# A change to a kernel

A Trainium2 kernel in Tile. Each change is traced through the code before it is run; then its result is given, and at the end why.

## The inputs

The reference program's inputs, by name, type and shape:

~~~text
L0_attn_x: float32 [32, 512, 256]
L0_attn_dn_g: float32 [256]
L0_attn_dn_b: float32 [256]
L0_attn_gates_w: float32 [256, 768]
L0_attn_gates_b: float32 [768]
L0_attn_lr_w: float32 [256, 1]
L0_attn_lr_b: float32 [1]
L0_attn_out_w: float32 [256, 256]
L0_attn_out_b: float32 [256]
L0_attn_mn_g: float32 [256]
L0_attn_mn_b: float32 [256]
L0_attn_w1: float32 [256, 256]
L0_attn_b1: float32 [256]
L0_attn_w2: float32 [256, 256]
L0_attn_b2: float32 [256]
L0_ffn_w_gate: int32 [768, 256]
L0_ffn_w_up: int32 [768, 256]
L0_ffn_w_down: int32 [256, 768]
~~~

## The kernel

This version passes the check below. Parts that the changes do not touch are left out, as marked.

~~~python
from contextlib import ExitStack
from itertools import chain
import concourse.bass as bass
import concourse.tile as tile
from concourse import mybir
from concourse.bass import ts
from concourse.masks import make_identity
from concourse._compat import with_exitstack
F32 = mybir.dt.float32
I32 = mybir.dt.int32
AF = mybir.ActivationFunctionType
ALU = mybir.AluOpType
AX = mybir.AxisListType
P = 128
B = 32
# ... lines 16 to 40 left out
):
    nc = tc.nc
    N, T, C = x.shape
    HID = w_gate.shape[0]
    NT = T // P
    NF = C // P
    NH = HID // P
    NB = P // B
    LEAD = 16
    NS = 2
    NORM, STORE, START, TURN, MIX, EARLY = 3, 8, 13, 15, 28, 56
# ... lines 52 to 58 stand in the diff
    half = const.tile([P, NS * NT], F32)
    nc.gpsimd.memset(half, 0.5)
    neghalf = const.tile([P, 2 * NT], F32)
    nc.gpsimd.memset(neghalf, -0.5)
    def zeros(shape, name):
# ... lines 64 to 66 left out
    NC = NS * NT
# ... lines 68 to 70 left out
    wk = ctx.enter_context(tc.tile_pool(name="wk", bufs=2))
    small = ctx.enter_context(tc.tile_pool(name="small", bufs=4))
    dram = ctx.enter_context(tc.tile_pool(name="dram", bufs=2, space=bass.MemoryType.DRAM))
    ps_a = ctx.enter_context(tc.tile_pool(name="ps_a", bufs=3, space=bass.MemoryType.PSUM))
    ps_x = ctx.enter_context(tc.tile_pool(name="ps_x", bufs=1, space=bass.MemoryType.PSUM))
    ps_f = ctx.enter_context(tc.tile_pool(name="ps_f", bufs=4, space=bass.MemoryType.PSUM))
    class Columns:
        def __init__(self, n):
            self.nq = P // (n * NT * NB)
            self.nc = B // self.nq
            self.unit = const.tile([P, self.nc, B], F32, name=f"unit{n}")
            first = wk.tile([B, self.nc, B], F32, tag="wl", name=f"first{n}", bufs=1)
            nc.gpsimd.memset(first, 0.0)
            nc.gpsimd.affine_select(
                out=first, in_=first, pattern=[[-1, self.nc], [1, B]],
                compare_op=ALU.not_equal, fill=1.0, base=0, channel_multiplier=-self.nc,
            )
            row = dram.tile([self.nq, self.nc, B], F32, name=f"row{n}")
            nc.gpsimd.dma_start(row, first[: self.nq])
            nc.gpsimd.dma_start(
                self.unit, row.unsqueeze(0).to_broadcast([P // self.nq, self.nq, self.nc, B])
# ... lines 92 to 96 left out
        return wk.tile([P, NT, C], F32, tag="a", name=name, bufs=6)
    def load_a(s):
        if s.a is None:
            s.a = big(f"a_{s.n}")
        load_x(s.n, s.a)
    sides = []
    class Side:
# ... lines 104 to 107 left out
        def run(self, cols):
            self.owed += cols * self.rate
            while self.owed > 0.0 and not self.over:
                w = next(self.gen, self)
                self.over = w is self
                self.owed -= 1.0 if w is None or self.over else w
        def finish(self):
            for _ in self.gen:
                pass
            self.over = True
            if self in sides:
                sides.remove(self)
# ... lines 120 to 130 left out
    GC = 3 * C + 1
    LAST = P - 1
    CUTS = [(C, 2 * C), (0, C), (2 * C, GC)]
    wa = const.tile([P, NF, C], F32, name="wa")
    lT = const.tile([P, NF, C], F32, name="lT")
    rv = const.tile([P, NF, C], F32, name="rv")
    beside = ps_x.tile([P, 2, C], F32, name="beside")
    wl = beside[:, 0, :]
    growing = beside[:, 1, :].rearrange("p (c r) -> p c r", r=B)
    obrow = const.tile([P, C], F32, name="obrow")
# ... lines 141 to 146 stand in the diff
            self.gb = wk.tile([1, GC], F32, tag="feat", name="gb", bufs=4)
# ... lines 148 to 153 stand in the diff
            nc.sync.dma_start(self.glast, dn_g[C - 1 : C].partition_broadcast(P))
            self.put = wk.tile([P, NF, P], F32, tag="rhs", name="put", bufs=4)
            nc.gpsimd.memset(self.put, 0.0)
            nc.gpsimd.tensor_copy(self.put[:, :, LAST:P], self.dnb.unsqueeze(2))
        def load(self, lo_, hi_, queue):
            top = min(hi_, 3 * C)
            for f in range(NF):
                queue.dma_start(
                    self.gw[f][:, lo_:top], gates_w[f * P : (f + 1) * P, lo_:top]
                )
            queue.dma_start(self.gb[:, lo_:top], gates_b[lo_:top].unsqueeze(0))
            queue.dma_start(
                self.wlast[:, lo_:top], gates_w[C - 1, lo_:top].partition_broadcast(P)
            )
            if hi_ > top:
                for f in range(NF):
                    queue.dma_start(self.gw[f][:, top:hi_], lr_w[f * P : (f + 1) * P, :])
                queue.dma_start(self.gb[:, top:hi_], lr_b.unsqueeze(0))
                queue.dma_start(
# ... lines 173 to 178 stand in the diff
            for f in range(NF):
                nc.tensor.matmul(
                    pb, lhsT=self.put[:, f, :], rhs=self.gw[f][:, cut],
# ... lines 182 to 187 stand in the diff
            for f in range(NF):
                nc.vector.scalar_tensor_tensor(
                    out=self.wt[f][:, cut], in0=self.gw[f][:, cut],
# ... lines 191 to 201 stand in the diff
            self.rooms += 1
            return self.room[:, self.rooms - 1]
        def turned(self, lo_, name):
            dst = self.scratch(name)
            for o in range(NF):
                pt = ps_f.tile([P, 512], F32, tag="mm", name=f"p{name}_{o}")
                for f in range(NF):
                    nc.tensor.transpose(
                        pt[:, ts(f, P)], self.wt[f][:, lo_ + o * P : lo_ + (o + 1) * P], ident
                    )
                nc.scalar.copy(dst[:, o, :], pt[:, :C])
            return dst
        def product(self, dst, leftT, right, name):
            pp = ps_f.tile([P, NF, C], F32, tag="mm", name=f"p{name}")
            for m in range(NF):
                for o in range(NF):
                    nc.tensor.matmul(
                        pp[:, m, :], lhsT=leftT[:, o, ts(m, P)], rhs=right[:, o, :],
# ... lines 220 to 234 stand in the diff
            pl = ps_f.tile([P, C], F32, tag="mm", name="pwl")
            for f in range(NF):
                nc.vector.tensor_scalar(
                    spread_[:, f, :], ident, self.wt[f][:, 3 * C : GC], None, ALU.mult
                )
                nc.tensor.matmul(
# ... lines 241 to 251 stand in the diff
            nc.sync.dma_start(self.obs, out_b.partition_broadcast(P))
    NP = NH // 2
    wdS = const.tile([P, NP, 7, P], F32, name="wdS")
    wgS = const.tile([P, NP, 7, P], F32, name="wgS")
    wuS = const.tile([P, NP, 7, P], F32, name="wuS")
    class Dequant:
        def __init__(self, src, name, place, k):
            rows, self.cols = src.shape
            self.name, self.parts = name, []
            for r0 in range(0, rows // P, k):
                m = min(k, rows // P - r0)
                wi = place[len(self.parts)] if isinstance(place, list) else (
# ... lines 264 to 266 left out
                self.parts.append((r0, m, wi))
            self.src = src
        def load(self):
            for r0, m, wi in self.parts:
# ... lines 271 to 273 left out
        def scale(self):
            for r0, m, wi in self.parts:
                nc.gpsimd.tensor_scalar(wi.bitcast(F32), wi, WSCALE, None, ALU.mult)
        def turn(self, dst):
            for r0, m, wi in self.parts:
                wf = wi.bitcast(F32)
                for cc in range(self.cols // P):
                    pt = ps_f.tile([P, 512], F32, tag="mm", name=f"{self.name}_t{cc}_{r0}")
                    for r in range(m):
                        nc.tensor.transpose(pt[:, ts(r, P)], wf[:, r, ts(cc, P)], ident)
                    dst(cc, r0, m, pt[:, : m * P])
                    yield
    class Stationary:
        def __init__(self, dst):
            self.dst = dst
            self.a21 = wk.tile([P, NP, P], F32, tag="fz", name="a21", bufs=4)
        def put(self, cc, r0, m, pt):
            dst, some = self.dst, slice(r0 // 2, (r0 + m) // 2)
            pt = pt.rearrange("p (j i r) -> p j i r", i=2, r=P)
            nc.scalar.copy(dst[:, some, cc, :], pt[:, :, 0, :])
            nc.scalar.copy(dst[:, some, 3, :] if cc else self.a21[:, some, :], pt[:, :, 1, :])
            if cc == NF - 1 and r0 + m == NH:
                b = lambda i: dst[:, :, i, :]
                two = lambda o, x, y, op: nc.gpsimd.tensor_tensor(o, x, y, op)
                two(b(4), self.a21, b(3), ALU.add)
                two(b(6), b(0), self.a21, ALU.subtract)
                two(b(5), b(4), b(0), ALU.subtract)
# ... lines 301 to 307 stand in the diff
            nc.scalar.copy(wdS[:, j, 6, :] if k else self.b12[:, j, :], pt[:, P:])
            if cc == NH - 1:
                b = lambda i: wdS[:, :, i, :]
                minus = lambda o, x, y: nc.gpsimd.tensor_tensor(o, x, y, ALU.subtract)
                minus(b(5), self.b12, b(0))
                minus(b(3), b(6), b(5))
                minus(b(4), b(6), self.b12)
# ... lines 315 to 325 left out
    class Norm:
# ... lines 327 to 348 left out
        def apply(self, c, dst):
            nc.scalar.activation(
                dst, self.src[:, c, :], AF.Identity,
                bias=self.mr[:, c : c + 1], scale=self.r[:, c : c + 1],
# ... lines 353 to 359 left out
            pt = ps.tile([P, 512], F32, tag="mm", name=f"tp_{tag}_{f}")
# ... lines 361 to 367 left out
    class Turn:
        def __init__(self, tag):
            self.tag = tag
            self.blocks = wk.tile([P, NF * NB, NT, B], F32, tag="turn", name=f"turn_{tag}")
# ... lines 372 to 393 left out
    def normalized(s):
# ... lines 395 to 430 left out
        nc.vector.tensor_copy(s.a[:, :, C - 1 : C], s.r2[:, 1, :].unsqueeze(2))
        yield
        if n // NS == 1:
            s.ag = wk.tile([P, NF, T], F32, tag="aT", name=f"ag_{n}")
        else:
            s.ag = wk.tile([P, NF, T], F32, tag="feat", name=f"ag_{n}", bufs=4)
        if n >= 2 * NS:
# ... lines 438 to 442 left out
            for _ in range(4):
# ... lines 444 to 446 left out
    def rates(s):
        n = s.n
        s.lr = small.tile([P, NT], F32, tag="lr", name=f"lr_{n}", bufs=5)
        for c in range(NT):
            junk = wk.tile([P, C], F32, tag="h", name=f"jl_{n}_{c}", bufs=3)
            nc.vector.tensor_tensor_reduce(
                out=junk, in0=s.a[:, c, :], in1=wl, scale=1.0, scalar=0.0,
                op0=ALU.mult, op1=ALU.add, accum_out=s.lr[:, c : c + 1],
            )
            yield
        nc.gpsimd.tensor_tensor(s.lr, s.lr, s.r2[:, 0, :], ALU.mult)
        yield
    def to_keys(s):
        to_features(s.a, s.ag, f"a{s.n}", ps_f, plain=True)
    def keys(s, o):
# ... lines 462 to 468 stand in the diff
                start=(f == 0), stop=(f == NF - 1),
            )
        if n >= 2 * NS:
            nc.scalar.copy(natural(s.kT[:, o, :]), grouped(pk))
        else:
            nc.scalar.copy(s.kT[:, o, :], pk)
        spend(NF * 512)
    def in_order(s):
        if s.n < 2 * NS:
            s.aT = s.ag
            return
        s.aT = wk.tile([P, NF, T], F32, tag="aT", name=f"aT_{s.n}")
        for f in range(NF):
            nc.scalar.copy(natural(s.aT[:, f, :]), grouped(s.ag[:, f, :]))
# ... lines 483 to 492 stand in the diff
                start=(f == 0), stop=(f == NF - 1),
# ... lines 494 to 504 stand in the diff
        for i in range(NB):
            rows = slice(i * B, (i + 1) * B)
            nc.sync.dma_start(
                given[:, i, : B * B].rearrange("b (r c) -> r b c", c=B), s.gd[rows, :, rows]
            )
    def norms(g, given, seqs):
        ss = small.tile([P, NS, NT], F32, tag="ss", name=f"ss_{g}", bufs=2)
        nc.sync.dma_start(
            ss.rearrange("p s t -> p (s t)"),
            given.rearrange("s b i e -> (s b) (i e)")[:, :: B + 1].rearrange("q t -> t q"),
        )
        yield
        kn = small.tile([P, NS, NT], F32, tag="kn", name=f"kn_{g}", bufs=2)
        nc.gpsimd.tensor_tensor(
            kn.rearrange("p s t -> p (s t)"), ss.rearrange("p s t -> p (s t)"), half, ALU.pow
        )
        yield 4
        for slot, s in enumerate(seqs):
            s.kn = kn[:, slot, :]
            nc.gpsimd.tensor_tensor(s.kn, s.kn, s.r2[:, 0, :], ALU.mult)
        yield
# ... lines 526 to 537 stand in the diff
        yield LEAD * B
        few = ps_a.tile([P, 4, P], F32, tag="mm", name=f"few_{g}")
        di, ndi, kept = few[:, 0, :B], few[:, 1, :B], few[:, 2, : B // 2]
        nc.vector.reciprocal(di, diag)
        nc.vector.tensor_scalar(ndi, di, -1.0, None, ALU.mult)
        nc.vector.tensor_tensor(
            blocks, blocks, ndi.unsqueeze(2).to_broadcast([P, B, B]), ALU.mult
        )
        yield B
        work = lambda name: wk.tile([P, ncol, 2, B], F32, tag="xt", name=f"{name}_{g}")
        even, odd = blocks[:, 0::2, :], blocks[:, 1::2, :]
        under = flat[:, B : B * B : 2 * B + 2]
        nc.vector.tensor_copy(kept, under)
        above = ps_a.tile([P, B // 2, B], F32, tag="mm", name=f"above_{g}")
        nc.vector.tensor_tensor(
            above, even, kept.unsqueeze(2).to_broadcast([P, B // 2, B]), ALU.mult
        )
        yield B // 2
        nc.vector.tensor_tensor(odd, odd, above, ALU.add)
# ... lines 557 to 562 left out
        else:
            xc = ps_a.tile([P, ncol, B], F32, tag="mm", name="growing_0")
        over = lambda m: m.unsqueeze(1).to_broadcast([P, ncol, B // 2])
        own = work("own").rearrange("p c a r -> p a c r")[:, :, :, : B // 2]
        nc.vector.tensor_tensor(xc[:, :, 0::2], columns.unit[:, :, 0::2], over(di[:, 0::2]), ALU.mult)
        nc.vector.tensor_tensor(own[:, 0], columns.unit[:, :, 0::2], over(di[:, 0::2]), ALU.mult)
        nc.vector.tensor_tensor(own[:, 0], own[:, 0], over(kept), ALU.mult)
# ... lines 570 to 593 left out
        seqs[0].yb = wk.tile([P, NC, B], F32, tag="yb", name=f"yb_{g}")
        nc.sync.dma_start(seqs[0].yb, found.rearrange("s b i c r -> (i c) (s b) r"))
        for i in range(NB):
            mine = slice(i * B, (i + 1) * B)
# ... lines 598 to 610 left out
        pw = ps_a.tile([P, NC, 2, B], F32, tag="mm", name=f"pw_{n}_32")
# ... lines 612 to 622 left out
        py = ps_a.tile([P, NC, B], F32, tag="mm", name=f"py_{n}_32")
# ... lines 624 to 632 left out
        pw = ps_a.tile([P, NC, 2, B], F32, tag="mm", name=f"pw_{n}_64")
# ... lines 634 to 648 left out
        py = ps_a.tile([P, NC, 2 * B], F32, tag="mm", name=f"py_{n}_64")
# ... lines 650 to 666 left out
                pr = ps_a.tile([P, C], F32, tag="mm", name=f"pr_{n}_{i}")
# ... lines 668 to 677 left out
            pu = ps_a.tile([P, C], F32, tag="mm", name=f"pu_{n}_{i}")
# ... lines 679 to 684 left out
        s.pp = ps_f.tile([P, NF, C], F32, tag="mm", name=f"p{name}_{s.n}")
# ... lines 686 to 694 left out
    def gather(s):
        yield from contract(s, s.dp, s.a, NT, "f")
        s.fT = wk.tile([P, NF, C], F32, tag="fz", name=f"fT_{s.n}", bufs=4)
        nc.scalar.copy(s.fT, s.pp)
        nc.gpsimd.tensor_copy(s.a[:, :, C - 1 : C], s.hlast)
    def through_values(s):
        yield from contract(s, s.fT, rv, NF, "z")
        s.z = wk.tile([P, NF, C], F32, tag="fz", name=f"z_{s.n}", bufs=4)
        nc.scalar.copy(s.z, s.pp)
    def through_keys(s):
        yield from contract(s, lT, s.z, NF, "m", beside=False)
        s.m = wk.tile([P, NF, C], F32, tag="fz", name=f"m_{s.n}", bufs=4)
        nc.scalar.copy(s.m[:, : NF - 1, :], s.pp[:, : NF - 1, :])
        nc.vector.tensor_tensor(s.m[:, NF - 1, :], s.pp[:, NF - 1, :], obrow, ALU.add)
        spend(NF * NF * C)
    class Project:
# ... lines 711 to 713 left out
        def step(self, c):
            if c % 2 == 0:
                self.po = self.ps.tile([P, 2, C], F32, tag="mm", name=f"po_{self.tag}_{c}")
            for f in range(self.nk):
                src = self.srcT[f] if isinstance(self.srcT, list) else self.srcT[:, f, :]
                nc.tensor.matmul(
                    self.po[:, c % 2, :], lhsT=src[:, ts(c, P)], rhs=self.w[:, f, :],
                    start=(f == 0), stop=(f == self.nk - 1),
                )
            if self.factor is not None and c % 2 == 1:
                for i in (c - 1, c):
                    nc.vector.scalar_tensor_tensor(
                        out=self.acc[:, i, :], in0=self.po[:, i % 2, :],
                        scalar=self.factor[:, i : i + 1], in1=self.acc[:, i, :],
                        op0=ALU.mult, op1=ALU.add,
                    )
            elif c % 2 == 1:
# ... lines 731 to 741 stand in the diff
        return s.n < NS or (stage == "f" and s.n >= N - NS)
    def normed(s, stage):
        whole(normed_steps(s, stage))
    def normed_steps(s, stage):
        t = Turn(f"{stage}{s.n}")
        s.turn = t
        if by_tensor(s, stage):
            for c in range(NT):
                s.norm.apply(c, t.plain[:, c, :])
                yield
            return
        for c in range(NT):
            h = wk.tile([P, C], F32, tag="h", name=f"h_{stage}{s.n}_{c}", bufs=3)
            s.norm.apply(c, h)
            t.chunk(h, c)
            yield
        t.send()
    def turned(s, stage):
        s.hT = wk.tile([P, NF, T], F32, tag="feat", name=f"hT_{stage}{s.n}", bufs=4)
        if by_tensor(s, stage):
            to_features(s.turn.plain, s.hT, f"{stage}{s.n}", ps_a)
        else:
            s.turn.fetch(s.hT)
# ... lines 765 to 767 left out
    def biased(s):
        nc.gpsimd.tensor_tensor(
            s.xt, s.xt, b2s.unsqueeze(1).to_broadcast([P, NT, C]), ALU.add
        )
    def residual(s):
        s.acc = s.a
        nc.vector.tensor_tensor(s.acc, s.acc, s.xt, ALU.add)
    def mlp_in(s, o):
        n = s.n
        if o == 0:
            s.act = wk.tile([P, NF, T], F32, tag="ka", name=f"act_{n}")
        pa = ps_f.tile([P, 512], F32, tag="mm", name=f"pa_{n}_{o}")
        for f in range(NF):
            nc.tensor.matmul(
                pa, lhsT=w1s[:, f, ts(o, P)], rhs=s.hT[:, f, :],
                start=(f == 0), stop=(f == NF - 1),
            )
        for c in range(0, NT, NT // 2):
            some = slice(c, c + NT // 2)
            nc.scalar.activation(
                natural(s.act[:, o, :])[:, :, some], grouped(pa)[:, :, some], AF.Relu,
                bias=b1s[:, o : o + 1], scale=1.0,
            )
        spend(NF * 512)
    def mlp_out(s, half_, between=lambda: None):
        if half_ == 0:
            s.project = Project(ps_f, s.acc, s.act, w2s, NF, f"m{s.n}")
            s.norm = Norm(s.acc, f"f{s.n}")
        for c in (2 * half_, 2 * half_ + 1):
            s.project.step(c)
        between()
        s.norm.measure(2 * half_)
    def mixed(s):
        tag = {"tag": "ka"} if s.n % NS == 0 else {"tag": "blocks", "bufs": 1}
        hS = wk.tile([P, 4, T // 2], F32, name=f"hS_{s.n}", **tag)
        t1, t2, t3, t4 = [hS[:, i] for i in range(4)]
        block = lambda f, t: s.hT[:, f, t * (T // 2) : (t + 1) * (T // 2)]
        minus = lambda o, x, y: nc.gpsimd.tensor_tensor(o, x, y, ALU.subtract)
        s.B = {
            1: block(0, 0), 2: block(1, 0), 3: block(1, 1), 4: t4, 5: t1,
            6: t2, 7: t3,
        }
        minus(t1, block(0, 1), block(0, 0))
        yield
        minus(t2, block(1, 1), t1)
        yield
        minus(t3, block(1, 1), block(0, 1))
        yield
        minus(t4, block(1, 0), t2)
        yield
    class Unit:
# ... lines 819 to 837 left out
            self.y = ps_f.tile([P, 512], F32, tag="mm", name=f"py{self.name}")
            self.y = self.y[:, : T // 2]
            self.mul(self.y, 1, True, True)
            self.top = wk.tile([P, 2, T // 2], F32, tag="fz", name=f"top_{self.name}", bufs=4)
            nc.scalar.copy(self.top[:, 0], self.y)
        def p2(self, later):
            self.z = ps_f.tile([P, 2, T // 2], F32, tag="mm", name=f"pz{self.name}")
# ... lines 845 to 851 left out
        def p7(self, later):
# ... lines 853 to 859 left out
            else:
                to = self.out(1, 1)
# ... lines 862 to 885 left out
    def gated(seqs):
        units = []
        for s in seqs:
            s.hid = wk.tile([P, NH, T], F32, tag="hid", name=f"hid_{s.n}")
# ... lines 890 to 892 left out
        for n in range(len(units) + 1):
            new = units[n] if n < len(units) else None
            old = units[n - 1] if n else None
# ... lines 896 to 917 left out
        for _, f in owed:
            f()
    class Down:
# ... lines 921 to 935 left out
            po = (ps_a if self.s.n == N - NS else ps_f).tile([P, 4, P], F32, tag="mm", name=f"po_x_{name}")
# ... lines 937 to 950 left out
        def own(self):
            acc = self.acc
            first = acc[:, :, :P]
            nc.gpsimd.tensor_tensor(first, first, self.x, ALU.add)
            nc.gpsimd.tensor_tensor(acc[:, 0, :P], acc[:, 0, :P], self.e, ALU.add)
        def combined(self, between=lambda: None):
            name = f"{self.s.n}_{self.half}"
            po = ps_f.tile([P, 4, P], F32, tag="mm", name=f"po_y_{name}")
            self.products(po, [(0, (0, 0), 3), (2, (1, 0), 5), (3, (0, 1), 6), (1, (1, 1), 4)])
            between()
            w = wk.tile([P, 3, P], F32, tag="uv", name=f"uv_{name}", bufs=1)
            acc, flat = self.acc, self.acc.rearrange("p c d -> p (c d)")
            twice = lambda m: m.unsqueeze(1).to_broadcast([P, 2, P])
            add = lambda o, x, y: nc.vector.tensor_tensor(o, x, y, ALU.add)
# ... lines 965 to 969 left out
            nc.gpsimd.tensor_tensor(
                flat[:, P:], flat[:, P:], w.rearrange("p b d -> p (b d)"), ALU.add
# ... lines 972 to 979 left out
    def downs(seqs):
        return [Down(s, h) for s in seqs for h in range(NT // 2)]
    n_pairs = N // NS
    pairs = [[Seq(g * NS + i) for i in range(NS)] for g in range(n_pairs)]
    def prepare(seqs):
        for s in seqs:
            yield from normalized(s)
    def solution(seqs):
        yield from merge(seqs)
        gens = [solve(s) for s in seqs]
        while gens:
            for gen in list(gens):
                if next(gen, gens) is gens:
                    gens.remove(gen)
            yield
    def new_given(g):
        return dram.tile([NS, NT, NB, B * B + B], F32, tag="given", name=f"given_{g}")
    def grams(s):
        for j in range(NT):
            gram(s, j)
    def begun(seqs, given):
        gens = norms(seqs[0].n, given, seqs), invert(seqs[0].n, given, seqs)
# ... lines 1002 to 1008 stand in the diff
        more = lambda *between: next(combined, lambda *b: [f() for f in b])(*between)
        step = lambda: rest and next(sol, None)
        more()
        mlp_in(one, 0)
        step()
        norm = normed_steps(two, "m")
        next(norm)
        next(norm)
        mlp_in(one, 1)
        step()
        whole(norm)
        turned(two, "m")
        residual(one)
        if rest:
            sides_[0].finish()
        mlp_out(one, 0, step)
        mlp_out(one, 1)
        step()
        if rest:
            normed(one, "f")
        for d in rest[:2]:
            d.store()
        more(step)
        mlp_in(two, 0)
        residual(two)
        mlp_in(two, 1)
        if not rest:
            normed(one, "f")
        step()
        mlp_out(two, 0)
        step()
        turned(one, "f")
        whole(mixed(one))
        if following:
            load_a(following[0])
        mlp_out(two, 1)
        step()
# ... lines 1046 to 1051 stand in the diff
            residual(s)
        rest[0].combined()
        mlp_in(one, 0)
        mlp_in(one, 1)
        rest[1].combined()
        mlp_out(one, 0)
        mlp_out(one, 1)
        mlp_in(two, 0)
        mlp_in(two, 1)
        normed(one, "f")
        rest[2].combined()
        mlp_out(two, 0)
        mlp_out(two, 1)
        turned(one, "f")
        normed(two, "f")
        whole(mixed(one))
# ... lines 1068 to 1078 stand in the diff
            pass
        for d, _ in quantized:
            d.scale()
        for s in following:
            to_keys(s)
            for o in range(NF):
                keys(s, o)
            in_order(s)
        pb = ps_f.tile([P, NF], F32, tag="mm", name="pb1")
        for o in range(NF):
            for f in range(NF):
                nc.tensor.matmul(
                    pb[:, o : o + 1], lhsT=w1s[:, f, ts(o, P)], rhs=mnb[:, f : f + 1],
                    start=(f == 0), stop=(f == NF - 1),
                )
        nc.vector.tensor_tensor(b1s, b1s, pb, ALU.add)
        for f in range(NF):
# ... lines 1096 to 1139 stand in the diff
    def values_phase(seqs, following, given, downs_left):
        one, two = seqs
        if not following:
            units = iter(downs_left)
            whole(gather(one))
            whole(gather(two))
            fetch_residual(one)
            biased(one)
            whole(through_values(one))
            next(units).both()
            whole(through_keys(one))
            fetch_residual(two)
            biased(two)
            whole(through_values(two))
            answer(one)
            whole(through_keys(two))
            normed(one, "m")
            next(units).both()
            turned(one, "m")
            answer(two)
            normed(two, "m")
            next(units).both()
            next(units).both()
            turned(two, "m")
            return
        a, b = following
        sides_ = sides_of(begun(following, given), INVERT)
        rest_ = chain(*[rates(s) for s in following])
        some = lambda n: [next(rest_, None) for _ in range(n)]
        units = iter(downs_left)
        combined = iter([d.combined for d in downs_left[:2]])
        some(10)
# ... lines 1172 to 1174 left out
        whole(through_values(one))
        some(2)
        next(units).both()
        whole(through_keys(one))
        third = next(units)
        third.plain()
        answer(one)
        third.mix()
        biased(one)
        whole(gather(two))
        normed(one, "m")
        next(combined)()
        fetch_residual(two)
        whole(through_values(two))
        last = next(units)
        last.plain()
        whole(through_keys(two))
        turned(one, "m")
        in_order(a)
        biased(two)
        next(combined)()
        sides_[1].finish()
        next(sides_[0].gen)
        answer(two)
        last.mix()
        in_order(b)
        return sides_
    with tc.manual_schedule(engines={
        mybir.EngineType.PE, mybir.EngineType.DVE, mybir.EngineType.Activation,
        mybir.EngineType.SP, mybir.EngineType.Pool,
    }):
# ... lines 1206 to 1211 stand in the diff
                wk.tile([P, 4 * C], I32, tag="turn", name="integers_g0"),
                wk.tile([P, 2 * C], I32, tag="fz", name="integers_g1", bufs=4),
            ],
        ]
        quantized = [
            (Dequant(w_down, "wd", places[0][:, 0], 2), Combined().put),
# ... lines 1218 to 1225 stand in the diff
            load_a(s)
        w1s = matrix(w1, "w1s")
        w2s = matrix(w2, "w2s")
        b1s = by_feature(b1, "b1s", nc.sync)
        b2s = const.tile([P, C], F32, name="b2s")
# ... lines 1231 to 1254 stand in the diff
        for g in range(n_pairs):
            new = pairs[g]
# ... lines 1257 to 1267 stand in the diff
                if following:
                    given = new_given(g + 1)
                    early = iter([
                        step for q, m in zip(following, given) for step in
                        [lambda q=q, o=o: keys(q, o) for o in range(NF)]
                        + [lambda q=q, j=j: gram(q, j) for j in range(NT)]
                        + [lambda q=q, m=m: give(q, m)]
                    ])
# ... lines 1276 to 1284 stand in the diff
                            d.store()
                    if following and i == TURN + 1:
                        load_a(following[1])
                    if i == NORM:
                        norm = normed_steps(old[1], "f")
                    if NORM <= i < TURN:
                        next(norm, None)
                    if i == TURN:
                        turned(old[1], "f")
                    if i == MIX:
                        mix = mixed(old[1])
                    if i >= MIX and i % 2 == 0:
                        next(mix, None)
                    if i == START and following:
                        prep = Side(prepare(following), 2 * 64, PREPARE)
                for _ in sol:
                    pass
                if prep:
                    prep.finish()
                for step in early:
                    step()
                rest = downs(old)
                sides_ = values_phase(new, following, given, rest)
            older, old = old, new
        last_middle(old, rest)
        work = gated(old)
        rest = []
        for i, _ in enumerate(work):
            if i == 14:
                turned(old[1], "f")
            if i == 34:
                whole(mixed(old[1]))
# ... lines 1317 to 1348 left out
~~~

## The check

Each version is built for the chip and then run in the instruction-level simulator with its race detector on. The run must end, and the outputs must be finite and agree with the reference within bounds. A version can fail by a data race, a semaphore race, a deadlock, NaN or inf, wrong values, a read of memory that it has not written, or a refusal by the build. The simulator fills memory that was never written with NaN and refuses most reads of bytes that still belong to an earlier tile. Tile gives a tile its slot at its first write; tiles of one tag take their slots in the order in which the code first writes them, while other ready work may be reordered; a deadlock over slots is found when the kernel is built. The race detector takes semaphore waits and drains, with what follows from them, as order. Queue order serves between TensorE's matmuls and transposes, except in the row-tile case below; on another engine it does not order a compute instruction's write after an earlier compute instruction's read, whatever the distance. It also counts as data races, when nothing orders them, two engines on one PSUM bank and 32-partition quadrant, reads included; two matmuls from different row tiles of one tiling mode into one bank and quadrant; and two Pool instructions in which different Q7 cores both read or both write the same 16 partitions, the cores being counted from each operand's start partition. A wait on an engine's compute instruction covers its earlier compute instructions. Most reads of SBUF or PSUM bytes last written under another tensor's name are refused, padding included.

## Change 1, to the kernel above

~~~diff
--- before.py
+++ after.py
@@ -52,7 +52,7 @@
     BEGIN = 17
     PREPARE = 14 * 1024
     INVERT = 17 * 1024
-    INVERT_FIRST = 15 * 1024
+    INVERT_FIRST = 17 * 1024
     const = ctx.enter_context(tc.tile_pool(name="const", bufs=1))
     ident = const.tile([P, P], F32)
     make_identity(nc, ident)
@@ -141,6 +141,7 @@
     sel = const.tile([1, P], F32, name="sel")
     nc.gpsimd.memset(sel, 0.0)
     nc.gpsimd.memset(sel[:, LAST:P], 1.0)
+    whole = lambda gen: [None for _ in gen]
     class Gates:
         def __init__(self, gw):
             self.gw = gw
@@ -148,6 +149,8 @@
             self.wlast = wk.tile([P, GC], F32, tag="feat", name="wlast", bufs=4)
             self.wt = [wk.tile([P, GC], F32, tag="dp", name=f"wt{f}") for f in range(NF)]
             self.load(*CUTS[0], nc.scalar)
+            self.room = wk.tile([P, NH, NF, C], F32, tag="hid", name="room")
+            self.rooms = 0
             self.dnb = by_feature(dn_b, "dnb", nc.sync)
             self.dng = by_feature(dn_g, "dng", nc.sync)
             self.glast = const.tile([P, 1], F32, name="glast")
@@ -173,6 +176,9 @@
                     self.wlast[:, top:hi_], lr_w[C - 1].partition_broadcast(P)
                 )
         def fold(self, lo_, hi_):
+            self.gain(lo_, hi_)
+            return self.bias(lo_, hi_)
+        def bias(self, lo_, hi_):
             cut = slice(lo_, hi_)
             pb = ps_f.tile([P, 512], F32, tag="mm", name=f"pbias_{lo_}")
             pb = pb[:, : hi_ - lo_]
@@ -182,6 +188,9 @@
                     start=(f == 0), stop=False,
                 )
             nc.tensor.matmul(pb, lhsT=sel, rhs=self.gb[:, cut], start=False, stop=True)
+            return self.wt[NF - 1][:, cut], pb
+        def gain(self, lo_, hi_):
+            cut = slice(lo_, hi_)
             nc.vector.tensor_scalar(
                 self.wlast[:, cut], self.wlast[:, cut], self.glast, None, ALU.mult
             )
@@ -191,11 +200,12 @@
                     scalar=self.dng[:, f : f + 1], in1=self.wlast[:, cut],
                     op0=ALU.mult, op1=ALU.subtract,
                 )
-            nc.vector.tensor_tensor(
-                self.wt[NF - 1][:, cut], self.wt[NF - 1][:, cut], pb, ALU.add
-            )
-        def keys(self):
-            self.fold(*CUTS[0])
+        def shift(self, to, pb):
+            nc.vector.tensor_tensor(to, to, pb, ALU.add)
+        def keys(self, between):
+            folded = self.fold(*CUTS[0])
+            between()
+            self.shift(*folded)
             for f in range(NF):
                 nc.scalar.copy(wa[:, f, :], self.wt[f][:, C : 2 * C])
         def scratch(self, name):
@@ -220,15 +230,15 @@
                         start=(o == 0), stop=(o == NF - 1),
                     )
             nc.scalar.copy(dst, pp)
-        def rest(self):
-            nc.vector.tensor_scalar(obrow, self.obs, ident[:, LAST:P], None, ALU.mult)
-            self.fold(*CUTS[1])
-            self.fold(*CUTS[2])
+        def rest(self, prep):
+            for folded in [self.bias(*cut) for cut in CUTS[1:]]:
+                self.shift(*folded)
             kT_ = self.turned(C, "wkT")
             qT_ = self.turned(0, "wqT")
             vT_ = self.turned(2 * C, "wvT")
             self.product(lT, kT_, qT_, "lT")
             self.product(rv, vT_, self.ow, "rv")
+            whole(prep)
             ones = wk.tile([P, P], F32, tag="wl", name="ones", bufs=1)
             nc.gpsimd.memset(ones, 1.0)
             spread_ = wk.tile([P, NF, P], F32, tag="rhs", name="spread", bufs=4)
@@ -241,11 +251,13 @@
                     pl[:, ts(f, P)], lhsT=ones, rhs=spread_[:, f, :], start=True, stop=True
                 )
             nc.scalar.copy(wl, pl)
+        def gains(self):
+            for cut in CUTS[1:]:
+                self.gain(*cut)
+            nc.vector.tensor_scalar(obrow, self.obs, ident[:, LAST:P], None, ALU.mult)
         def load_rest(self):
             self.load(*CUTS[1], nc.sync)
             self.load(*CUTS[2], nc.sync)
-            self.room = wk.tile([P, NH, NF, C], F32, tag="hid", name="room")
-            self.rooms = 0
             self.ow = self.scratch("ow")
             nc.sync.dma_start(self.ow, out_w.rearrange("(c p) o -> p c o", p=P))
             self.obs = wk.tile([P, C], F32, tag="rhs", name="obs", bufs=4)
@@ -301,7 +313,7 @@
                 two(b(2), b(1), b(5), ALU.subtract)
     class Combined:
         def __init__(self):
-            self.b12 = wk.tile([P, NP, P], F32, tag="fz", name="b12", bufs=4)
+            self.b12 = wk.tile([P, NP, P], F32, tag="uv", name="b12", bufs=1)
         def put(self, cc, r0, m, pt):
             j, k = cc // 2, cc % 2
             nc.scalar.copy(wdS[:, j, k, :], pt[:, :P])
@@ -462,7 +474,7 @@
         n = s.n
         if o == 0:
             s.kT = wk.tile([P, NF, T], F32, tag="ka", name=f"kT_{n}")
-        pk = ps_a.tile([P, 512], F32, tag="mm", name=f"pk_{n}_{o}")
+        pk = (ps_f if n // NS == 1 else ps_a).tile([P, 512], F32, tag="mm", name=f"pk_{n}_{o}")
         for f in range(NF):
             nc.tensor.matmul(
                 pk, lhsT=wa[:, f, ts(o, P)], rhs=s.ag[:, f, :],
@@ -483,10 +495,22 @@
     def gram(s, j):
         n = s.n
         if j == 0:
-            s.gd = wk.tile([P, NT, P], F32, tag="gd", name=f"gd_{n}", bufs=2)
             s.go = {}
+            if n // NS == 1:
+                if n % NS == 0:
+                    pairs[1][1].some = s.some = wk.tile(
+                        [P, NS, NT * (NT + 3) // 2 * P - T // 2], F32, tag="hid", name="grams",
+                    )
+                mine = s.some[:, n % NS]
+                s.gd = mine[:, : NT * P].rearrange("p (b r) -> p b r", b=NT)
+                end = NT * P
+                for i in range(NT - 1):
+                    s.go[i] = mine[:, end : end + (NT - 1 - i) * P]
+                    end += (NT - 1 - i) * P
+            else:
+                s.gd = wk.tile([P, NT, P], F32, tag="gd", name=f"gd_{n}", bufs=2)
         w = (NT - j) * P
-        pg = ps_a.tile([P, 512], F32, tag="mm", name=f"pg_{n}_{j}")
+        pg = (ps_f if n // NS == 1 else ps_a).tile([P, 512], F32, tag="mm", name=f"pg_{n}_{j}")
         for f in range(NF):
             nc.tensor.matmul(
                 pg[:, :w], lhsT=s.kT[:, f, ts(j, P)], rhs=s.kT[:, f, j * P :],
@@ -494,11 +518,17 @@
             )
         nc.scalar.copy(s.gd[:, j, :], pg[:, 0:P])
         if j < NT - 1:
-            s.go[j] = wk.tile([P, w - P], F32, tag=f"go{j}", name=f"go_{n}_{j}", bufs=2)
+            if n // NS != 1:
+                s.go[j] = wk.tile([P, w - P], F32, tag=f"go{j}", name=f"go_{n}_{j}", bufs=2)
             nc.scalar.copy(s.go[j], pg[:, P:w])
         spend(NF * w)
     def give(s, given):
-        s.gs = wk.tile([P, NT, 2, B], F32, tag="gs", name=f"gs_{s.n}")
+        if s.n // NS == 1:
+            s.gs = s.some[:, s.n % NS, NT * (NT + 1) // 2 * P :].rearrange(
+                "p (b a r) -> p b a r", b=NT, r=B
+            )
+        else:
+            s.gs = wk.tile([P, NT, 2, B], F32, tag="gs", name=f"gs_{s.n}")
         second = s.gd.rearrange("p b (a h r) -> p b a h r", h=2, r=B)[:, :, :, 1, :]
         nc.scalar.copy(s.gs, second)
         s.gs = s.gs.rearrange("p b a r -> p b (a r)")
@@ -526,12 +556,17 @@
     def invert(g, given, seqs):
         blocks = wk.tile([P, B, B], F32, tag="blocks", name=f"blocks_{g}", bufs=1)
         n, nq, ncol = len(seqs), columns.nq, columns.nc
-        nc.sync.dma_start(
-            blocks,
-            given.rearrange("s b i e -> (s b i) e")[:, : B * B].unsqueeze(1).to_broadcast(
-                [n * NT * NB, nq, B * B]
-            ),
-        )
+        parts = n if g == 0 else 1
+        for q in range(parts):
+            rows = slice(q * (n // parts), (q + 1) * (n // parts))
+            nc.sync.dma_start(
+                blocks[q * (P // parts) : (q + 1) * (P // parts)],
+                given[rows].rearrange("s b i e -> (s b i) e")[:, : B * B].unsqueeze(1).to_broadcast(
+                    [n // parts * NT * NB, nq, B * B]
+                ),
+            )
+            if q + 1 < parts:
+                yield
         flat = blocks.rearrange("p i j -> p (i j)")
         diag = flat[:, 0 : B * B : B + 1]
         yield
@@ -731,11 +766,13 @@
                 both = self.acc[:, c - 1 : c + 1, :]
                 nc.vector.tensor_tensor(both, both, self.po, ALU.add)
             spend(self.nk * C)
-    def answer(s):
+    def answer(s, between=lambda: None):
         pr = Project(ps_f, s.a, s.aT, s.m, NF, f"d{s.n}", s.r2[:, 0, :])
         s.norm = Norm(s.a, f"m{s.n}")
         for c in range(NT):
             pr.step(c)
+            if c == 1:
+                between()
             if c % 2 == 1:
                 s.norm.measure(c - 1)
     def by_tensor(s, stage):
@@ -1002,7 +1039,6 @@
         for gen in gens[::-1]:
             next(gen)
         return gens
-    whole = lambda gen: [None for _ in gen]
     def middle(old, rest, sides_, sol, following):
         one, two = old
         combined = iter([d.combined for d in rest[2:]])
@@ -1046,6 +1082,33 @@
         if not rest:
             next(sides_[0].gen)
             sides_[0].finish()
+    def first_middle(old, newer, sides_, sol, following):
+        one, two = old
+        step = lambda: next(sol, None)
+        normed(two, "m")
+        mlp_in(one, 0)
+        mlp_in(one, 1)
+        turned(two, "m")
+        sides_[1].finish()
+        next(sides_[0].gen)
+        sides_[0].finish()
+        residual(one)
+        for s in newer:
+            whole(rates(s))
+        mlp_out(one, 0)
+        mlp_out(one, 1)
+        residual(two)
+        mlp_in(two, 0)
+        step()
+        mlp_in(two, 1)
+        normed(one, "f")
+        step()
+        mlp_out(two, 0, step)
+        turned(one, "f")
+        step()
+        whole(mixed(one))
+        mlp_out(two, 1, step)
+        load_a(following[0])
     def last_middle(old, rest):
         one, two = old
         for s in old:
@@ -1068,11 +1131,9 @@
         rest[3].combined()
         for d in rest:
             d.store()
-    def first_values(seqs, following, norms_, inverse, given):
+    def first_values(seqs, following, norms_, inverse, given, prep):
         one, two = seqs
-        for _ in normalized(following[1]):
-            pass
-        gates.rest()
+        gates.rest(prep)
         for _ in inverse:
             pass
         for _ in norms_:
@@ -1096,44 +1157,34 @@
             nc.vector.tensor_scalar(w1s[:, f, :], w1s[:, f, :], mng[:, f : f + 1], None, ALU.mult)
         turns = [d.turn(dst) for d, dst in quantized]
         for turn in turns[:2]:
-            for _ in turn:
-                pass
-        turns = turns[2]
+            whole(turn)
+        for s, m in zip(following, given):
+            grams(s)
+            give(s, m)
+        gens = begun(following, given)
         for s in seqs:
-            for _ in rates(s):
-                pass
+            whole(rates(s))
         for _ in solution(seqs):
-            next(turns, None)
-        for _ in turns:
-            pass
+            next(turns[2], None)
+        whole(turns[2])
+        sides_ = sides_of(gens, INVERT_FIRST)
+        next(gens[1])
         whole(gather(one))
-        whole(gather(two))
-        gram(following[0], 0)
+        other = gather(two)
+        next(other)
         fetch_residual(one)
         biased(one)
         whole(through_values(one))
-        gram(following[0], 1)
+        whole(other)
+        whole(through_keys(one))
         fetch_residual(two)
         biased(two)
         whole(through_values(two))
-        gram(following[0], 2)
-        whole(through_keys(one))
-        gram(following[0], 3)
-        give(following[0], given[0])
-        answer(one)
-        whole(through_keys(two))
+        answer(one, lambda: whole(through_keys(two)))
         normed(one, "m")
         answer(two)
-        gram(following[1], 0)
         turned(one, "m")
-        gram(following[1], 1)
-        gram(following[1], 2)
-        gram(following[1], 3)
-        give(following[1], given[1])
-        for s in following:
-            for _ in rates(s):
-                pass
-        return sides_of(begun(following, given), INVERT_FIRST)
+        return sides_
     def sides_of(gens, cols):
         kn, inverse = gens
         return Side(kn, 0, 1), Side(inverse, B * (LEAD + 4 + 3 * B // 2), cols)
@@ -1206,6 +1257,8 @@
         first = pairs[0]
         gw = [wk.tile([P, GC], F32, tag="a", name=f"gw{f}", bufs=6) for f in range(NF)]
         size = NH * C
+        load_a(first[0])
+        gates = Gates(gw)
         places = [
             wk.tile([P, 2, size], I32, tag="hid", name="integers"),
             [
@@ -1218,8 +1271,6 @@
             (Dequant(w_gate, "wg", places[1], 4), Stationary(wgS).put),
             (Dequant(w_up, "wu", places[0][:, 1], 4), Stationary(wuS).put),
         ]
-        load_a(first[0])
-        gates = Gates(gw)
         load_a(first[1])
         gates.load_rest()
         for s in pairs[1]:
@@ -1231,24 +1282,42 @@
         nc.sync.dma_start(b2s, b2.partition_broadcast(P))
         mng = by_feature(mn_g, "mng", nc.sync)
         mnb = by_feature(mn_b, "mnb", nc.sync)
-        for _ in normalized(first[0]):
-            pass
+        some = lambda gen, n: [next(gen, None) for _ in range(n)]
+        whole(normalized(first[0]))
         to_keys(first[0])
-        gates.keys()
-        for _ in normalized(first[1]):
-            pass
+        prep = normalized(first[1])
+        gates.keys(lambda: some(prep, NT - 1))
+        some(prep, 2)
         given = new_given(0)
-        for i, s in enumerate(first):
-            if i:
-                to_keys(s)
-                for _ in normalized(pairs[1][0]):
-                    pass
-            for o in range(NF):
-                keys(s, o)
-            in_order(s)
-            grams(s)
-            give(s, given[i])
-        norms_, inverse = begun(first, given)
+        some(prep, 2)
+        keys(first[0], 0)
+        some(prep, 1)
+        keys(first[0], 1)
+        some(prep, 1)
+        in_order(first[0])
+        grams(first[0])
+        give(first[0], given[0])
+        inverse = invert(first[0].n, given, first)
+        next(inverse)
+        whole(prep)
+        to_keys(first[1])
+        prep = normalized(pairs[1][0])
+        some(prep, NT + 3)
+        gates.gains()
+        last = normalized(pairs[1][1])
+        some(last, NT + 1)
+        keys(first[1], 0)
+        some(prep, 1)
+        keys(first[1], 1)
+        some(prep, 1)
+        in_order(first[1])
+        grams(first[1])
+        give(first[1], given[1])
+        some(last, NT)
+        whole(prep)
+        next(inverse)
+        norms_ = norms(first[0].n, given, first)
+        next(norms_)
         for d, _ in quantized:
             d.load()
         older = old = None
@@ -1257,11 +1326,14 @@
             following = pairs[g + 1] if g + 1 < n_pairs else None
             if not old:
                 given = new_given(1)
-                sides_ = first_values(new, following, norms_, inverse, given)
+                sides_ = first_values(new, following, norms_, inverse, given, last)
                 rest = []
             else:
                 sol = solution(new)
-                middle(old, rest, sides_, sol, following)
+                if rest:
+                    middle(old, rest, sides_, sol, following)
+                else:
+                    first_middle(old, new, sides_, sol, following)
                 prep = None
                 solved = False
                 early = iter(())
@@ -1276,9 +1348,7 @@
                 for i, _ in enumerate(gated(old)):
                     if i >= EARLY and i % 2 == 0 and solved:
                         next(early, lambda: None)()
-                    if i == BEGIN and not rest:
-                        sides_[1].finish()
-                    if i % 3 == 2 and (rest or i >= BEGIN + 4):
+                    if i % 3 == 2:
                         solved = next(sol, sol) is sol
                     if i == STORE:
                         for d in rest[2:]:
~~~

### Trace

1. Hunks in order.
- `INVERT_FIRST` becomes 17 * 1024, a rate only.
- `whole` is defined earlier.
- `room` (tag "hid") is requested in `Gates.__init__`.
- `fold` is split into `gain`, `bias` and `shift`. `rest` takes `prep`, and `gains` computes `obrow`.
- `b12` goes from tag "fz" to "uv", bufs=1.
- Pair 1's `pk` and `pg` go from `ps_a` to `ps_f`.
- Pair 1's `gd`, `go` and `gs` become slices of one "hid" tile, `grams`.
- `invert` for g == 0 loads `blocks` with two DMAs.
- `answer` takes `between`.
- `first_middle` is new; `first_values` is reordered.
- The driver interleaves `normalized` generators, and the gated loop loses BEGIN.

2. Sizes. `places` shows `w_gate` in parts of 4 and 2 rows, so NH = 6 and NP = 3. `integers` [P, 2, NH*C] matches `hid` [P, NH, T] if T = 512 and C = 256, so NT = 4 and NF = 2. `b12` is [P, 3, 128], exactly the shape of `w = wk.tile([P, 3, P], F32, tag="uv"`. Its last reads are the Pool subtractions at `cc == NH - 1` in `turns[0]`, long before the first `Down.combined`. One slot serves both.

3. Does `grams` hold its slices? Per sequence it has 4 * 7 // 2 * 128 - 256 = 1536 floats. `gd` takes 0..512, `go[0]` 512..896, `go[1]` 896..1152 and `go[2]` 1152..1280. `gs` starts at `NT * (NT + 1) // 2 * P` = 1280 and takes 4*2*32 = 256, ending at 1536. Two sequences make 3072 floats, the same as NH * T. The rearrange with b=4, r=32 gives a=2, as before. `s.some` for sequence 3 is set by sequence 2 at j == 0, and `grams(s)` runs in that order. Every `go[j]` is written by `nc.scalar.copy(s.go[j], pg[:, P:w])` at matching width. No byte is shared or unwritten.

4. "hid" slots, two of them. First writes: `room` by the `ow` DMA in `load_rest`, `integers` by `d.load()`, then `grams` in `first_values`, `hid_0` and `hid_1`. `grams` needs `room` released: its last reads are the products of `gates.rest(prep)`, at the head of `first_values`. `hid_0` needs `integers`: `whole(turns[2])` precedes it. Neither wait points forward.

5. Can `hid_1` wait on `grams` while the solution of pair 1 still reads it? The solution gets five steps in `first_middle`: two plain, one in `mlp_out(two, 0, step)`, one plain, one in `mlp_out(two, 1, step)`. In the gated loop it gets one each at i = 2, 5, ..., 35, that is twelve more.
Sequence 1's units cannot finish before its mixture is done. That starts at MIX = 28, with calls at 28, 30, 32, 34 and 36. So likely seventeen or more steps are called for before `hid_1`'s first write. How many yields `merge` and `solve` have, and which is the last to read `go`, is in lines left out. Two levels of merge plus four block rows plausibly fit, but no printed line closes the count. This stays a risk of deadlock.

6. The split DMA in `invert`. n = 2, parts = 2, nq = 128 // 32 = 4. q = 0 writes `blocks[0:64]` from `given[0:1]` as [16, 4, 1024], 64 rows of 1024; q = 1 writes 64..128 from `given[1:2]`. The first `next(inverse)` follows `give(first[0], given[0])`, the second follows `give(first[1], given[1])`. So each DMA reads rows already written, and `given` is a tracked DRAM tile. The second `next` also passes `flat` and `diag`. For pair 1, g is 2 and parts is 1: the old form.

7. Does the split `fold` keep its arithmetic? `keys` runs `gain`, then `bias`, and `shift` after `between`. For CUTS[1:], `gates.gains()` runs in the driver, well before `rest` does `self.bias` and `self.shift`. `bias` reads `gw`, `put`, `gb` and `sel`; `gain` writes `wt` and `wlast`. Thus the shift lands on an already scaled `wt`. Both `pbias` banks are open together, two of four `ps_f` slots, in different banks. `obrow` reads `self.obs`, filled in `load_rest`, and is read only in `through_keys`.

8. The `normalized` generators. `first[1]` is finished by `whole(prep)` before `to_keys(first[1])`. `pairs[1][0]` is finished by the later `whole(prep)`, and `pairs[1][1]` by `whole(prep)` inside `rest`, before `to_keys(s)` for the following pair. Yield counts shape only the interleaving. Its statistics tiles are in lines left out.

9. Early `begun(following, given)`. `blocks_2` needs `blocks_0` free; `for _ in inverse: pass` runs first. `given` rows are written by the `give` loop just above. `next(gens[1])` after the solution only reaches `yield LEAD * B`, so no `ps_a` tile is taken before the solution of pair 0 is done with that pool. `hS_1` in "blocks" comes at MIX, after `sides_[1].finish()`.

10. "fz", four slots: `integers_g1`, two `a21`, then `fT_0`, `z_0`, `fT_1`, `m_0`, `z_1`, `m_1`. `turns` are exhausted before `fT_0`. At `m_0` the live ones are `z_0` and `fT_1`; `z_1` and `m_1` find freed slots. `next(other)` leaves one `ps_f` bank open while `z_0` takes another: two of four. The skill's rule that two open groups in one bank clear each other's bits is not touched, as each tile has a bank.

11. Does the earlier start of pair 1's inversion meet the tag "xt"? `work("own")` is "xt", two slots. With the lead skipped, the rate is 2176 / 17408 = 0.125 per column; `own` is due after about 64 owed, so near 512 columns, inside `gather(one)`. Whether `fetch_residual` uses this tag, and which later `work` tiles exist, is left out. `values_phase` likewise fetches both residuals before `sides_[1].finish()`, so nothing printed turns this into a cycle.

12. `first_middle`. `residual(one)` and `residual(two)` each follow that sequence's "m" `normed` and precede its `mlp_out`. `whole(rates(s))` for pair 1 precedes the first `step()`, so `lr` exists, and it follows `sides_[1].finish()`, so the `beside` bank is not in use by `growing` then. `act_0` and `act_1` in "ka" replace `kT_2` and `kT_3`, whose grams are done; `hS_0` takes `act_0`'s slot after `mlp_out(one, 1)`. `kn` is issued by `sides_[0].finish()`. The removed BEGIN finish is thereby covered. `following[0]` needs a third pair, which the `n >= 2 * NS` paths presuppose.

13. `answer(one, ...)` calls `through_keys(two)` at c == 1, after `z_1` is written and after both halves of `po` are consumed; `answer(two)` follows and finds `m_1`. Order holds.

14. Weighing: no printed line shows an unwritten read, an unordered access or an illegal operand. The open places are the "hid" slot of step 5 and, less, the "xt" slot of step 11; both would appear as a deadlock at build. The riskiest new access is `grams` in "hid", closed at its start by `gates.rest(prep)` and at its end only by the step count. The forecast is a pass, with deadlock the main alternative.

Verdict before the run: it passes the check (chance of passing: 71 in 100).

### Result

The version passed the check. It also gave the right result on a Trainium2 chip.

## Why change 1 passed

A near version deadlocked:

~~~text
DeadlockException: Deadlock detected!
Tile gs_2_711 (needed by I-712, InstTensorCopy from kernel.py::528) is waiting for a slot of tag 'gs' of pool 'wk' (bufs=2); all of that tag's slots are held by gs_0_285, gs_1_396.
Tile pg_3_3_732 (needed by I-733, InstMatmult from kernel.py::515) is waiting for a slot of tag 'mm' of pool 'ps_a' (bufs=3); all of that tag's slots are held by pg_3_0_717, pg_3_1_722, pg_3_2_727.
If the tiles on a line above must be live at the same time, raise bufs= for their tag or give some of them another tag.
  line 1409, in kernel: with _tile.TileContext(nc) as tc:
~~~

From that version to this one (the hunks that bear on the fault; 7 others are left out):

~~~diff
--- before.py
+++ after.py
@@ -500,5 +500,5 @@
                 if n % NS == 0:
                     pairs[1][1].some = s.some = wk.tile(
-                        [P, NS, NT * (NT + 1) // 2 * P], F32, tag="hid", name="grams",
+                        [P, NS, NT * (NT + 3) // 2 * P - T // 2], F32, tag="hid", name="grams",
                     )
                 mine = s.some[:, n % NS]
@@ -511,5 +511,5 @@
                 s.gd = wk.tile([P, NT, P], F32, tag="gd", name=f"gd_{n}", bufs=2)
         w = (NT - j) * P
-        pg = ps_a.tile([P, 512], F32, tag="mm", name=f"pg_{n}_{j}")
+        pg = (ps_f if n // NS == 1 else ps_a).tile([P, 512], F32, tag="mm", name=f"pg_{n}_{j}")
         for f in range(NF):
             nc.tensor.matmul(
@@ -524,5 +524,10 @@
         spend(NF * w)
     def give(s, given):
-        s.gs = wk.tile([P, NT, 2, B], F32, tag="gs", name=f"gs_{s.n}")
+        if s.n // NS == 1:
+            s.gs = s.some[:, s.n % NS, NT * (NT + 1) // 2 * P :].rearrange(
+                "p (b a r) -> p b a r", b=NT, r=B
+            )
+        else:
+            s.gs = wk.tile([P, NT, 2, B], F32, tag="gs", name=f"gs_{s.n}")
         second = s.gd.rearrange("p b (a h r) -> p b a h r", h=2, r=B)[:, :, :, 1, :]
         nc.scalar.copy(s.gs, second)
~~~

Change 1 moves pair 1's `grams(s)` and `give(s, m)` ahead of `solution(seqs)` for pair 0. That is where the version could most easily have broken. Pair 0 still holds both slots of tag "gs" (pool `wk`, bufs=2) through `gs_0` and `gs_1`, whose readers are likely in the solution (lines left out).

The near version allocated `s.gs = wk.tile([P, NT, 2, B], F32, tag="gs", ...)` for every sequence. Its message shows `gs_2` waiting for those two slots. It also shows `pg_3_3` waiting for `ps_a`, held by `pg_3_0`, `pg_3_1` and `pg_3_2`. The copies that empty those banks, `nc.scalar.copy(s.gd[:, j, :], ...)` and `nc.scalar.copy(s.go[j], ...)`, likely queue behind the blocked `gs_2` copy. Pair 0's solution, written later, then cannot start on TensorE.

This version keeps it right with `s.gs = s.some[:, s.n % NS, NT * (NT + 1) // 2 * P :]`. The `grams` tile grows from 1280 to 1536 floats per sequence to hold it. Pair 1 takes no "gs" slot; its `gd` and `go` already lay in `grams`. Moving `pg` to `ps_f` takes it off the pool in the message's second line; that move alone is not run.

The deciding rule, that a tile waits until a slot of its tag is free, comes from the message.

The trace in hindsight. The forecast was right, but its reasons only partly reach the cause. Step 3 showed that `gs` fits at 1280 to 1536, without overlap. No step asked why "gs" could not serve while `gs_0` and `gs_1` are held, and step 14 ranked other risks.

Step 12 is false in "`kn` is issued by `sides_[0].finish()`": the `ALU.pow` that writes `kn` comes before `yield 4` and is issued by `next(sides_[0].gen)`; `finish()` only issues the multiplications by `s.r2`.

Left-out lines carried step 5 (length of `merge` and `solve`, order in `gated`), step 8 (statistics tiles), step 10 (`contract`) and step 11 (the rate, `fetch_residual`, and `values_phase` fetching the first residual). The build settles the "hid" and "xt" doubts: neither deadlocks.

To carry over. When a change moves the next pair's tile writes ahead of the phase that reads the previous pair's tiles, count each tag those writes use against its bufs, and check what is queued on the same engine behind the first write that must wait.
